# A change to a kernel

A Trainium2 kernel in raw Bass. Each change is traced through the code before it is run; then its result is given, and at the end why.

## The inputs

From the reference program:

~~~python
kernel_name = 'mk_recurrent_d2_jaxref_r8_8f3f67'
~~~

The reference program's inputs, by name, type and shape:

~~~text
L0_attn_w: float32 [4, 512, 128]
L0_attn_Wq: float32 [128, 128]
L0_attn_Wk: float32 [128, 128]
L0_attn_Wv: float32 [128, 128]
L0_attn_Wr: float32 [128, 128]
L0_attn_u_bias: float32 [16, 8]
L0_attn_v_bias: float32 [16, 8]
L0_ffn_w_gate: int32 [384, 128]
L0_ffn_w_up: int32 [384, 128]
L0_ffn_w_down: int32 [128, 384]
L1_attn_Wqkv: float32 [384, 128]
L1_attn_bqkv: float32 [384]
L1_attn_Wproj: float32 [128, 128]
L1_attn_bproj: float32 [128]
L1_ffn_Wr: float32 [128, 8]
L1_ffn_Wi: float32 [8, 128, 128]
L1_ffn_Wo: float32 [8, 128, 128]
~~~

## The kernel

This version passes the check below. Parts that the changes do not touch are left out, as marked.

~~~python
from contextlib import ExitStack
import numpy as np
import concourse.bass as bass
from concourse import mybir
from concourse.alu_op_type import AluOpType as ALU
ACT = mybir.ActivationFunctionType
AX = mybir.AxisListType
F32 = mybir.dt.float32
BF16 = mybir.dt.bfloat16
F16 = mybir.dt.float16
I32 = mybir.dt.int32
P = 128
NB, L, D = 4, 512, 128
H, DH = 16, 8
TPB = L // P
T = NB * TPB
HID = 384
E_CNT, TOPK = 8, 2
SCALE = 1.0 / float(np.sqrt(np.float32(DH)))
DEQ = 1.0 / 127.0
EPS = 1e-5
# ... lines 22 to 28 stand in the diff
RAWC = TPB * WIN
CHUNKS = RAWC // L
AHEAD = 4
BD_RING = 3
GROUP = 2
T_LAG = 2
VS = 32
OW = 2 * (DH + 1)
WQ, WV, WK, WG, WU, WD, WI, WP, WQKV = 0, 1, 2, 3, 6, 9, 12, 20, 21
WBLOCKS = 24
QKVR = 3 * D + E_CNT
PV_DVE = 1
MOE_DVE = 4
RAW_ACT = (0, 1, 3)
def tables():
    freq = (1.0 / 10000.0 ** (np.arange(0, D, 2, dtype=np.float64) / D)).astype(np.float32).astype(np.float64)
    f = np.repeat(freq, 2)[:, None]
    odd = (np.arange(D) % 2)[:, None]
    def waves(pos):
        return np.where(odd, np.cos(f * pos), np.sin(f * pos))
    key = np.arange(L, dtype=np.float64)[None, :]
    place = np.zeros((D, 2 * L), np.float32)
    place[:, 0:L] = waves(key)
    place[:, L + 1:2 * L - 1] = waves(key[:, 0:L - 2] - (L - 1))
    tri = np.tile((np.arange(E_CNT)[None, :] < np.arange(E_CNT)[:, None]).astype(np.float32).reshape(1, -1), (P, 1))
    pick = np.zeros((P, OW), np.float32)
    for c in range(TPB):
        pick[c * VS:c * VS + OW] = np.eye(OW)
    return {"c_small": np.concatenate([np.eye(P, dtype=np.float32), tri, pick], 1), "c_place": place}
def window_pieces():
    pieces = [[] for _ in range(CHUNKS)]
# ... lines 60 to 69 left out
def build(nc, w, Wq, Wk, Wv, Wr, u_bias, v_bias, w_gate, w_up, w_down,
          Wqkv, bqkv, Wproj, bproj, Wr1, Wi, Wo, c_small, c_place, out):
    ctx = ExitStack()
    with ctx:
        def sb(name, shape, dt=F32):
            return ctx.enter_context(nc.sbuf_tensor(name, shape, dt))
        def sem(name):
            return ctx.enter_context(nc.semaphore(name))
        qv_parts = nc.dram_tensor("qv_parts", (NB, H, DH, SPLITS, L), BF16, kind="Internal").ap()
        qu_parts = nc.dram_tensor("qu_parts", (NB, H, DH, SPLITS, L), BF16, kind="Internal").ap()
        k_parts = nc.dram_tensor("k_parts", (NB, SPLITS, H, DH, SPLITS, L), BF16, kind="Internal").ap()
        rp_parts = nc.dram_tensor("rp_parts", (DH, SLOTS, H, 2 * L), BF16, kind="Internal").ap()
        l1_rows = nc.dram_tensor("l1_rows", (P, T - TPB, 3 * D), F32, kind="Internal").ap()
        windows = nc.dram_tensor("windows", (AHEAD, P, RAWC), F32, kind="Internal").ap()
# ... lines 84 to 107 left out
        o_all = sb("o_all", [P, T, H, DH + 1])
        rp_st = sb("rp_st", [P, H, 2 * L], BF16)
        qu_st = sb("qu_st", [P, 2, GROUP, L], BF16)
        qv_st = sb("qv_st", [P, 2, GROUP, L + 2], BF16)
        k_st = sb("k_st", [P, 2, GROUP, L], BF16)
        v_ext = sb("v_ext", [P, 2, TPB, H, VS])
        s_max = sb("s_max", [P, 8])
        arena = sb("arena", [P, 3 * NB * SPLITS * L // 2])
        parts = arena[:, :].bitcast(BF16).rearrange("p (a b s n) -> p a b s n", a=3, b=NB, s=SPLITS)
# ... lines 117 to 122 left out
        place = area(0, 2 * L)
        rp = area(2 * L, 2 * L)
        rp_split = area(4 * L, 3 * L).bitcast(BF16).rearrange("p (s n) -> p s n", s=SPLITS)
# ... lines 126 to 128 left out
                    turned_w_room]
        bd = [a.rearrange("p (i n) -> p i n", i=TPB) for a in bd_rooms]
        s_sb = area(2 * RAWC, 4, L)
        probT = arena[:, 0:2 * TPB * L].rearrange("p (a c n) -> p a c n", a=2, c=TPB)
        o_sb = arena[:, 2 * TPB * L:2 * TPB * L + 2 * L].rearrange("p (a n) -> p a n", a=2)
        bank = [ctx.enter_context(nc.psum_tensor(f"bank{i}", [P, 2, 512], F32)) for i in range(4)]
        def B(i):
            return bank[i // 2][:, i % 2, :]
        in_x = [sem(f"in_x{i}") for i in range(2)]
        in_wr, in_place, in_w0, in_wint, in_w1, in_small, in_bias, in_b1 = (
            sem(n) for n in ("in_wr", "in_place", "in_w0", "in_wint", "in_w1", "in_small", "in_bias", "in_b1"))
        block = ctx.enter_context(nc.Block())
        S = {}
        def s_(name):
            if name not in S:
                S[name] = sem(name)
            return S[name]
        names = ["cast", "dve_self", "sd", "xn_ready", "turned_a", "evac_v", "evac_a", "proj", "part1", "rest", "part2",
                 "part3_p", "part3_v", "aggr", "init", "v_zero", "rp_done", "rp_out", "rp_split", "rp_moved",
                 "turned_w", "evac_w", "evac_w2", "w16", "vt", "v_out", "v_ext", "x_high", "x_low",
                 "gu", "up", "th", "hg", "hT", "down", "th2", "ffn_ready",
                 "raw_done", "raw_act", "raw_dve", "scored", "summed", "shifted", "turned", "exped", "pvd", "o_out", "picked", "o_evac",
                 "qk", "x2_ready", "sd2", "xn2", "turned_b", "evac_b", "qkvd", "qkvb",
                 "wcd", "wcb", "moed", "moes", "lmax", "lexp", "pmax", "pexp", "attn", "attnT", "attnTs", "pj",
                 "spilled", "l1_in", "logits", "dots_old", "dots_new", "dots_dve", "dots_sum", "moe_gated", "xn3_a", "xn3_v",
                 "gth", "fin", "stored", "pool_order", "bias_rows", "product_used", "product", "probs",
                 "den", "gate_over", "gated", "moe_own", "moe_part", "offset", "gate"]
        for n in names:
            s_(n)
# ... lines 158 to 163 stand in the diff
        xr = w.rearrange("b (i p) c -> p (b i) c", p=P)
        outr = out.rearrange("b (i p) c -> p (b i) c", p=P)
        FILLS = 5
        dve_fills, act_fills = (1, 3), (0, 2, 4)
        TURNS = 6
        turn_bank = (0, 1, 6, 7, 0, 1)
        def turn_blocks(k):
            return range(WG + 4 * k, min(WG + 4 * k + 4, WBLOCKS))
        def after_part3(eng, n):
            eng.wait_ge(S["part3_v" if n % 2 else "part3_p"], n // 2 + 1)
        def after_fill(eng, f):
            if f in dve_fills:
                eng.wait_ge(S["evac_v"], dve_fills.index(f) + 1)
            else:
                eng.wait_ge(S["evac_a"], act_fills.index(f) + 1)
        def by_act(g):
            return g % CHUNKS in RAW_ACT
        def raw_bank(g):
            return B(4 + g % 2)
        act_chunks = [0]
        for g in range(PAIRS * CHUNKS):
            act_chunks.append(act_chunks[-1] + by_act(g))
        def after_raw_out(eng, g):
            if by_act(g):
                eng.wait_ge(S["raw_act"], act_chunks[g + 1])
            else:
                eng.wait_ge(S["raw_dve"], g + 1 - act_chunks[g + 1])
        def raw_spot(g):
            n, c = divmod(g, CHUNKS)
# ... lines 193 to 230 left out
        two = spare[:, 0:2 * NB * TPB * H].rearrange("p (n m x) -> p n m x", n=NB, m=2)
# ... lines 232 to 238 left out
            shape = [P, len(range(NB)[n]), len(range(NB)[m]), TPB, D]
            if shape[1] == 1:
                a = l1[:, n.start, :, 0:D].unsqueeze(1).to_broadcast([P] + shape[2:])
                return eng.tensor_tensor(dots[:, n.start, m], a, l1[:, m, :, D:2 * D], ALU.mult).then_inc(out, 1)
            b = l1[:, m.start, :, D:2 * D].unsqueeze(1).to_broadcast([P, shape[1]] + shape[3:])
            return eng.tensor_tensor(dots[:, n, m.start], l1[:, n, :, 0:D], b, ALU.mult).then_inc(out, 1)
        def value_product(eng, i, n):
            return eng.tensor_tensor(pv[:, i, n].rearrange("p m (h d) -> p m h d", h=H),
                                     sc[:, n, :, i * H:(i + 1) * H].unsqueeze(3).to_broadcast([P, NB, H, DH]),
                                     l1[:, :, i, 2 * D:].rearrange("p m (h d) -> p m h d", h=H), ALU.mult)
        BIASES = QKVR + D
        bias_room = w_int[:, :, :].rearrange("p a n -> p (a n)").bitcast(BF16)
        bias_split = [bias_room[:, k * BIASES:(k + 1) * BIASES] for k in range(SPLITS)]
        bias_rows = bias_room[:, SPLITS * BIASES:(SPLITS + 1) * BIASES]
        ones_rows = bias_room[:, (SPLITS + 1) * BIASES:(SPLITS + 1) * BIASES + P]
        @block.sync
        def _(sp):
            sp.dma_start(wr_nat, Wr).then_inc(in_wr, 16)
            sp.dma_start(w_nat[:, WQ, :], Wq).then_inc(in_w0, 16)
            sp.dma_start(w_nat[:, WV, :], Wv).then_inc(in_w0, 16)
            sp.dma_start(w_nat[:, WK, :], Wk).then_inc(in_w0, 16)
            sp.dma_start(x[:, 0:8, :], xr[:, 0:8, :]).then_inc(in_x[0], 16)
            sp.dma_start(place, c_place).then_inc(in_place, 16)
            sp.dma_start(x[:, 8:16, :], xr[:, 8:16, :]).then_inc(in_x[1], 16)
            sp.dma_start(w_nat[:, WI:WI + E_CNT, :], Wi.rearrange("e d h -> d e h")).then_inc(in_w1, 16)
            sp.dma_start(w_nat[:, WP, :], Wproj).then_inc(in_w1, 16)
            sp.dma_start(w_nat[:, WQKV:WQKV + 3, :], Wqkv.rearrange("(k p) c -> p k c", p=P)).then_inc(in_w1, 16)
            sp.dma_start(wT[:, WBLOCKS * D:], Wr1).then_inc(in_w1, 16)
            sp.dma_start(wo1[:, :, :], Wo.rearrange("e h d -> h e d")).then_inc(in_w1, 16)
# ... lines 268 to 277 stand in the diff
                for kind, scr in enumerate((qv_parts, qu_parts, k_parts)):
                    after_part3(sp, 3 * b + kind)
                    for r in range(SPLITS if kind == 2 else 1):
                        rows = (scr[b, r] if kind == 2 else scr[b]).rearrange("h d s n -> (h d) s n")
                        sp.dma_start(rows[:, 0:SPLITS - r], parts[:, kind, b, r:SPLITS]).then_inc(parts_out[b], 16)
                        if r:
                            sp.dma_start(rows[:, SPLITS - r:SPLITS], parts[:, kind, b, 0:r]).then_inc(parts_out[b], 16)
            def load_qv(g):
                b, h = divmod(GROUP * g, H)
                if h == 0:
# ... lines 288 to 307 stand in the diff
                after_raw_out(sp, CHUNKS * n + CHUNKS - 2)
                after_raw_out(sp, CHUNKS * n + CHUNKS - 1)
                if n >= AHEAD:
                    sp.wait_ge(window_in[(n - AHEAD) % BD_RING], 16 * ((n - AHEAD) // BD_RING + 1))
                sp.dma_start(windows[n % AHEAD], raw_sb[:, n % 2, :]).then_inc(window_out[n % 2], 16)
            def load_window(n):
                sp.wait_ge(window_out[n % 2], 16 * (n // 2 + 1))
                if n == 0:
                    for b in range(NB):
                        sp.wait_ge(parts_out[b], 16 * PARTS_OUT)
                if n == 2:
                    sp.wait_ge(S["turned_w"], TURNS)
                if n >= BD_RING:
                    sp.wait_ge(S["summed"], TPB * (n - BD_RING + 1))
                at = windows[n % AHEAD]
                sp.dma_start(bd[n % BD_RING], bass.AP(at.tensor, at.offset + P - 1, [[RAWC - 1, P], [WIN, TPB], [1, L]]))\
                    .then_inc(window_in[n % BD_RING], 16)
            store_parts(0)
            store_parts(1)
            load_qv(0)
            load_qv(1)
            load_quk(0)
            store_parts(2)
            store_parts(3)
            for n in range(AHEAD):
                store_window(n)
                if n % GROUP == 1:
                    load_qv((n + 3) // GROUP)
                if n >= 2:
                    load_window(n - 2)
            load_quk(1)
            def store_l1(b):
                sp.wait_ge(S["qkvb"], TPB * (b + 1))
                sp.dma_start(l1_rows[:, TPB * b:TPB * b + TPB, :], qkv_st[:, :, 0:3 * D]).then_inc(S["spilled"], 16)
            def load_l1():
                for half in range(2):
                    sp.wait_ge(window_out[half], 16 * PAIRS // 2)
                sp.wait_ge(S["spilled"], 16 * (NB - 1))
                sp.dma_start(l1[:, 0:NB - 1].rearrange("p n i c -> p (n i c)"),
                             l1_rows.rearrange("p t c -> p (t c)")).then_inc(S["l1_in"], 16)
            for n in range(PAIRS):
                b, at = l1_step(n)
                if at == 11:
                    store_l1(b)
                if n % GROUP == 0 and n + 2 * GROUP <= PAIRS and n >= GROUP:
                    load_quk(n // GROUP + 1)
                if n + 2 < PAIRS:
                    load_window(n + 2)
                if n + AHEAD < PAIRS:
                    store_window(n + AHEAD)
                if n % GROUP == 1 and n + AHEAD + 3 < PAIRS:
                    load_qv((n + AHEAD + 3) // GROUP)
            load_l1()
            for i in range(TPB):
                sp.wait_ge(S["fin"], i + 1)
                sp.dma_start(group(outr, i), group(x, i)).then_inc(S["stored"], 16)
            sp.wait_ge(S["stored"], 16 * TPB)
        @block.gpsimd
# ... lines 366 to 372 stand in the diff
            def done(ins):
                order[0] += 1
                ins.then_inc(S["pool_order"], 1)
                pool.wait_ge(S["pool_order"], order[0])
            pool.wait_ge(in_wint, 48)
            for k in range(3):
                pool.tensor_copy(w_nat[:, WG + 3 * k:WG + 3 * k + 3, :], w_int[:, 3 * k:3 * k + 3, :]).then_inc(S["cast"], 1)
            for k in range(2):
                cols = slice(k * L, k * L + L)
                pool.wait_ge(S["rp_out"], k + 1)
                done(pool.tensor_copy(rp_split[:, 0, cols], rp[:, cols]))
                done(pool.tensor_tensor(rp[:, cols], rp[:, cols], rp_split[:, 0, cols], ALU.subtract))
                done(pool.tensor_copy(rp_split[:, 1, cols], rp[:, cols]))
                pool.tensor_tensor(rp_split[:, 2, cols], rp[:, cols], rp_split[:, 1, cols], ALU.subtract)\
                    .then_inc(S["rp_split"], 1)
            for n in range(0, 3 * NB, 2):
                pool.wait_ge(S["part2"], n + 1)
                pool.tensor_tensor(parts[:, n % 3, n // 3, 2, :], rests[n % 5], parts[:, n % 3, n // 3, 1, :],
                                   ALU.subtract).then_inc(S["part3_p"], 1)
            pool.wait_ge(S["part3_v"], 3 * NB // 2)
            pool.wait_ge(S["part3_p"], 3 * NB // 2)
            for b in range(NB):
                cols = slice(b * L, (b + 1) * L)
# ... lines 396 to 402 stand in the diff
            done(pool.memset(zero, 0.0))
            for k in range(SPLITS):
                zeros = zero[:, 0:1].to_broadcast([P, BIASES])
                done(pool.tensor_tensor(bias_split[k], b_row[:, :], zeros, ALU.add))
                if k < SPLITS - 1:
                    done(pool.tensor_tensor(b_row[:, :], b_row[:, :], bias_split[k], ALU.subtract))
                row = slice(32 * k, 32 * k + 1)
                done(pool.tensor_tensor(bias_rows[row, :], bias_split[k][row, :], zeros[row, :], ALU.add))
            pool.memset(ones_rows, 1.0).then_inc(S["bias_rows"], 1)
            for half in range(2):
                pool.memset(v_ext[:, half].rearrange("p c h d -> p (c h d)"), 0.0).then_inc(S["v_zero"], 1)
            pool.wait_ge(S["v_zero"], 2)
            for odd in range(2):
                at = odd * (DH + 1) + DH
                for half in range(2):
                    pool.memset(v_ext[:, half, :, odd::2, at:at + 1], 1.0).then_inc(S["v_zero"], 1)
            def spread_values(b):
                pool.wait_ge(S["v_out"], b + 1)
                if b >= 2:
                    pool.wait_ge(S["pvd"], (b - 1) * H)
                for odd in range(2):
                    at = odd * (DH + 1)
                    pool.tensor_copy(v_ext[:, b % 2, :, odd::2, at:at + DH],
                                     o_all[:, TPB * b:TPB * b + TPB, odd::2, 0:DH]).then_inc(S["v_ext"], 1)
            pool.wait_ge(S["v_zero"], 6)
            spread_values(0)
            def shift(U):
                pool.wait_ge(S["summed"], U + 1)
                pool.tensor_scalar(s_sb[:, U % 4, :], s_sb[:, U % 4, :], -1.0, s_max[:, U % 8:U % 8 + 1],
                                   ALU.mult, ALU.add).then_inc(S["shifted"], 1)
            def heads(a):
                return a.rearrange("p t (h d) -> p t h d", h=H)
            def gate_over(b, lo, hi):
                f = heads(batch(ffn, b)[:, lo:hi])
                pool.wait_ge(S["den"], b + 1)
                pool.wait_ge(S["ffn_ready"], b + 1)
                done(pool.tensor_tensor(f, f, den[:, lo:hi].unsqueeze(3).to_broadcast([P, hi - lo, H, DH]), ALU.mult))
                pool.tensor_tensor(f, f, batch(o_all, b)[:, lo:hi, :, 0:DH], ALU.mult).then_inc(S["gate_over"], 1)
            def normed(b, i):
                t = TPB * b + i
                pool.wait_ge(S["offset"], b + 1)
                pool.tensor_scalar(xn[:, t, :], x[:, t, :], rstd[:, t:t + 1], offset[:, t:t + 1],
                                   ALU.mult, ALU.add).then_inc(S["xn2"], 1)
            def expert_sum(b, i):
                k = TPB * b + i
                tmp = gated_room(b, i)
                pool.wait_ge(S["gated"], k + 1)
                done(pool.tensor_tensor(tmp[:, 0:2 * D], tmp[:, 0:2 * D], tmp[:, 2 * D:4 * D], ALU.add))
                done(pool.tensor_tensor(tmp[:, 0:D], tmp[:, 0:D], tmp[:, D:2 * D], ALU.add))
                pool.wait_ge(S["moe_own"], k + 1)
                pool.tensor_tensor(moe[:, k, :], moe[:, k, :], tmp[:, 0:D], ALU.add).then_inc(S["moe_part"], 1)
            for n in range(PAIRS):
                b, at = l1_step(n)
                for i in range(TPB):
                    shift(TPB * n + i)
                    if i == 0 and n % H == 4 and n // H + 1 < NB:
                        spread_values(n // H + 1)
                    if at == 2 and i == 1:
                        gate_over(b, 0, TPB)
                    if at == 4:
                        normed(b, i)
                    if (at, i) in ((11, 2), (13, 0), (14, 2), (15, 2)):
                        expert_sum(b, {11: 0, 13: 1, 14: 2, 15: 3}[at])
            last = NB - 1
            gate_over(last, 2, TPB)
            pool.wait_ge(S["l1_in"], 16)
            pool.wait_ge(S["o_evac"], PAIRS // 2)
            old = slice(0, last)
            for n in range(last):
                dot_products(pool, S["dots_old"], slice(n, n + 1), old)
            pool.wait_ge(S["qkvb"], T)
            dot_products(pool, S["dots_new"], old, slice(last, NB))
            def value_products(i):
                pool.wait_ge(S["probs"], 1)
                for n in range(NB - PV_DVE):
                    ins = value_product(pool, i, n)
                ins.then_inc(S["product"], 1)
            for i in range(TPB):
                value_products(i)
                expert_sum(last, i)
        @block.scalar
        def _(act):
            act.dma_start(small[:, :], c_small).then_inc(in_small, 16)
            act.dma_start(vb_col[:, :], v_bias.rearrange("h (d o) -> (h d) o", o=1)).then_inc(in_bias, 16)
            act.dma_start(ub_col[:, :], u_bias.rearrange("h (d o) -> (h d) o", o=1)).then_inc(in_bias, 16)
            act.dma_start(w_int[:, 0:3, :], w_gate.rearrange("(k p) c -> p k c", p=P)).then_inc(in_wint, 16)
            act.dma_start(w_int[:, 3:6, :], w_up.rearrange("(k p) c -> p k c", p=P)).then_inc(in_wint, 16)
            act.dma_start(w_int[:, 6:9, :], w_down.rearrange("d (k h) -> d k h", k=3)).then_inc(in_wint, 16)
            act.wait_ge(S["turned_a"], 1)
            act.activation(wT_all[:, 0:L], B(0), ACT.Copy).then_inc(S["evac_a"], 1)
# ... lines 493 to 499 stand in the diff
                act.wait_ge(S["turned_a"], f + 1)
                act.activation(xnT[:, (f - 1) * L:f * L], B(f), ACT.Copy).then_inc(S["evac_a"], 1)
            def x_high(b):
                cols = slice(b * L, (b + 1) * L)
                after_fill(act, b + 1)
                act.wait_ge(S["turned_a"], FILLS)
                act.activation(x16[:, b, 0], xnT[:, cols], ACT.Copy).then_inc(S["x_high"], 1)
            def part1(n):
                b, kind = n // 3, n % 3
                act.wait_ge(S["proj"], 2 * b + (1 if kind < 2 else 2))
                src = B(2 * b + (kind == 2))
                if kind < 2:
                    act.activation(parts[:, kind, b, 0, :], src, ACT.Identity,
                                   bias=(vb_col, ub_col)[kind][:, 0:1]).then_inc(S["part1"], 1)
                else:
                    act.activation(parts[:, kind, b, 0, :], src, ACT.Copy).then_inc(S["part1"], 1)
            def part2(n):
                act.wait_ge(S["rest"], n + 1)
                act.activation(parts[:, n % 3, n // 3, 1, :], rests[n % 5], ACT.Copy).then_inc(S["part2"], 1)
            act.wait_ge(in_bias, 32)
            for n in range(3 * NB + 2):
                if n < 3 * NB:
                    part1(n)
                if n >= 2:
                    part2(n - 2)
            for k in range(2):
                act.wait_ge(S["turned_w"], k + 1)
                act.activation(wT[:, WG * D + k * L:WG * D + (k + 1) * L], B(turn_bank[k]), ACT.Copy).then_inc(S["evac_w"], 1)
            act.wait_ge(S["evac_w"], 2)
            act.activation(w16, wT[:, WG * D:(WG + 6) * D], ACT.Copy).then_inc(S["w16"], 1)
            for b in range(NB):
                act.wait_ge(S["vt"], b + 1)
                act.activation(o_all[:, TPB * b:TPB * b + TPB, :, 0:DH],
# ... lines 533 to 547 left out
            def raw_out(g):
                act.wait_ge(S["raw_done"], g + 1)
                n, c = divmod(g, CHUNKS)
# ... lines 551 to 556 left out
            for g in range(AHEAD * CHUNKS):
# ... lines 558 to 602 left out
            for n in range(PAIRS):
                for i in range(TPB):
                    U = TPB * n + i
                    for part in ((i,) if i < TPB - 1 else (i, i + 1)):
                        if n + AHEAD < PAIRS and by_act((n + AHEAD) * CHUNKS + part):
                            raw_out((n + AHEAD) * CHUNKS + part)
# ... lines 609 to 632 left out
            for back in range(T_LAG, 0, -1):
                exponentials(TPB * PAIRS - back)
            output_out(PAIRS - 1)
# ... lines 636 to 644 left out
            act.wait_ge(window_out[1], 16 * PAIRS // 2)
# ... lines 646 to 662 left out
        def _(dve):
# ... lines 664 to 697 left out
                                                   in1=parts[:, kind, b, 0, :], op0=ALU.add, op1=ALU.subtract)
                else:
                    ins = dve.tensor_tensor(rests[n % 5], src, parts[:, kind, b, 0, :], ALU.subtract)
                ins.then_inc(S["rest"], 1)
                if n % 2 == 0 and n >= 4:
                    part3(n - 3)
            part3(3 * NB - 3)
            part3(3 * NB - 1)
            for k in range(2, TURNS):
                dve.wait_ge(S["turned_w"], k + 1)
                n = len(turn_blocks(k)) * D
                dve.tensor_copy(wT[:, WG * D + k * L:WG * D + k * L + n], B(turn_bank[k])[:, 0:n]).then_inc(S["evac_w2"], 1)
            def hidden_gate(j):
                dve.wait_ge(S["th"], j + 1)
                dve.scalar_tensor_tensor(out=hg, in0=th, scalar=1.0, in1=B(7),
                                         op0=ALU.add, op1=ALU.mult).then_inc(S["hg"], 1)
            def hidden_up(j):
                dve.wait_ge(S["up"], j + 1)
                dve.wait_ge(S["hg"], j + 1)
                dve.tensor_tensor(hidden[:, j % 3, :], B(7), hg, ALU.mult).then_inc(S["hT"], 1)
            def ffn_out(b):
                dve.wait_ge(S["th2"], b + 1)
                dve.scalar_tensor_tensor(out=ffn[:, 4 * b:4 * b + 4, :].rearrange("p t c -> p (t c)"), in0=th,
                                         scalar=1.0, in1=B(7), op0=ALU.add, op1=ALU.mult).then_inc(S["ffn_ready"], 1)
            dve.wait_ge(S["part3_p"], 3 * NB // 2)
            dve.wait_ge(S["part3_v"], 3 * NB // 2)
            def raw_out(g):
                n = g // CHUNKS
                dve.wait_ge(S["raw_done"], g + 1)
# ... lines 727 to 736 stand in the diff
                if i == 0:
                    dve.wait_ge(window_in[n % BD_RING], 16 * (n // BD_RING + 1))
                if U >= 4:
                    dve.wait_ge(S["turned"], U - 3)
                dve.tensor_tensor_reduce(s_sb[:, U % 4, :], B(U % 2), bd[n % BD_RING][:, i, :], -1.0, BIG, ALU.add, ALU.min,
                                         s_max[:, U % 8:U % 8 + 1]).then_inc(S["summed"], 1)
            def outputs(g):
                b, h = 2 * g // H, 2 * g % H
                dve.wait_ge(S["picked"], g + 1)
                dve.tensor_copy(o_all[:, TPB * b:TPB * b + TPB, h:h + 2, :].rearrange("p t h d -> p t (h d)"),
                                B(7)[:, 0:TPB * OW].rearrange("p (t c) -> p t c", t=TPB)).then_inc(S["o_evac"], 1)
            def mark(ins):
                c[0] += 1
                ins.then_inc(S["qk"], 1)
                return c[0]
            def after(k):
                dve.wait_ge(S["qk"], k)
            def heads(a):
                return a.rearrange("p t (h d) -> p t h d", h=H)
            def denominators(b):
                dve.wait_ge(S["o_evac"], (b + 1) * H // 2)
                dve.reciprocal(den, batch(o_all, b)[:, :, :, DH]).then_inc(S["den"], 1)
            def result0(b, lo, hi):
                t = slice(TPB * b + lo, TPB * b + hi)
                return mark(dve.scalar_tensor_tensor(out=x[:, t], in0=ffn[:, t], scalar=DEQ ** 3 / 4, in1=x[:, t],
                                                     op0=ALU.mult, op1=ALU.add))
            def spreads(b, lo, hi, summed):
                after(summed)
                for t in range(TPB * b + lo, TPB * b + hi):
# ... lines 766 to 808 left out
                k = TPB * b + i
                m = moe[:, k, :]
                dve.wait_ge(S["gate"], b + 1)
                dve.wait_ge(S["moed"], 2 * k + 1)
                link(dve.tensor_scalar(m, src[:, 0:D], gate[:, i, 0:1], None, ALU.mult))
                for e in range(1, MOE_DVE):
                    ins = dve.scalar_tensor_tensor(out=m, in0=src[:, e * D:(e + 1) * D], scalar=gate[:, i, e:e + 1], in1=m,
                                                   op0=ALU.mult, op1=ALU.add)
                    if e < MOE_DVE - 1:
                        link(ins)
                ins.then_inc(S["moe_own"], 1)
            def moe_gate(b):
                dve.wait_ge(S["gth"], b + 1)
                m = batch(moe, b)
                dve.scalar_tensor_tensor(out=m, in0=th_moe(b), scalar=1.0, in1=m, op0=ALU.add, op1=ALU.mult)\
                    .then_inc(S["moe_gated"], 1)
            for n in range(PAIRS):
                for i in range(TPB):
                    U = TPB * n + i
                    for part in ((i,) if i < TPB - 1 else (i, i + 1)):
                        if n + AHEAD < PAIRS and not by_act((n + AHEAD) * CHUNKS + part):
                            raw_out((n + AHEAD) * CHUNKS + part)
                    add_scores(U)
                    b, k = ffn_step(n)
                    if i == 1 and k is not None and k < 3:
                        hidden_gate(3 * b + k)
                    if i == 3 and k == 3:
                        ffn_out(b)
                    if i == 3 and k is not None and k < 3:
# ... lines 838 to 843 stand in the diff
                    if at == 2 and i == 0:
                        denominators(b)
                    if at == 3 and i == 0:
                        dve.wait_ge(S["gate_over"], b + 1)
                        summed = result0(b, 0, TPB)
                    if at == 3 and i == 1:
                        spread = spreads(b, 0, TPB, summed)
                    if at == 3 and i == 2:
                        after(variances(b, 0, TPB, spread))
                        dve.sem_inc(S["x2_ready"], 1)
                    if at == 4 and i == 0:
                        norm_factors(b)
                    if at == 9 and i == 3:
                        ranked = router_max(b)
                    if at == 10 and i == 1:
                        router_gate(b, ranked)
                    if (at, i) in ((10, 3), (12, 1), (13, 1), (14, 3)):
                        experts(b, {10: 0, 12: 1, 13: 2, 14: 3}[at], B(7))
            last = NB - 1
            outputs(PAIRS // 2 - 1)
            denominators(last)
            f = heads(ffn[:, T - TPB:T - 2])
            dve.wait_ge(S["den"], NB)
            link(dve.tensor_tensor(f, f, den[:, 0:2].unsqueeze(3).to_broadcast([P, 2, H, DH]), ALU.mult))
            link(dve.tensor_tensor(f, f, o_all[:, T - TPB:T - 2, :, 0:DH], ALU.mult))
            summed = result0(last, 0, 2)
            dve.wait_ge(S["gate_over"], NB)
            summed2 = result0(last, 2, TPB)
            spread = spreads(last, 0, 2, summed)
# ... lines 873 to 878 left out
            def old_sums(n):
                dve.wait_ge(S["dots_old"], n + 1)
                dot_sums(sc[:, n, 0:last, :].rearrange("p m x -> p (m x)"),
                         dots[:, n, 0:last].rearrange("p m i (h d) -> p (m i h) d", d=DH))
# ... lines 883 to 892 left out
            dot_products(dve, S["dots_dve"], slice(last, NB), slice(0, NB))
            dve.wait_ge(S["dots_dve"], 1)
            dot_sums(sc[:, last].rearrange("p m x -> p (m x)"), dots[:, last].rearrange("p m i (h d) -> p (m i h) d", d=DH))
            dve.wait_ge(S["dots_new"], 1)
            for n in range(last):
                dot_sums(sc[:, n, last, :], dots[:, n, last].rearrange("p i (h d) -> p (i h) d", d=DH))
# ... lines 899 to 934 left out
        def _(pe):
# ... lines 936 to 943 left out
            for k in range(2):
                pe.matmul(B(5 + k), wrT, place[:, k * L:(k + 1) * L], start=True, stop=True).then_inc(S["rp_done"], 1)
# ... lines 946 to 955 left out
                        after_fill(pe, f)
                    after_fill(pe, b + 1)
                    pe.matmul(B(f), wT[:, blk * D:(blk + 1) * D], xnT[:, b * L:(b + 1) * L],
                              start=True, stop=True).then_inc(S["proj"], 1)
            def turn_weights(k):
                for j, blk in enumerate(turn_blocks(k)):
                    ins = pe.transpose(B(turn_bank[k])[:, j * P:(j + 1) * P], w_nat[:, blk, :], ident)
                ins.then_inc(S["turned_w"], 1)
            pe.wait_ge(S["cast"], 3)
            pe.wait_ge(in_w1, 80)
            for k in range(2):
                pe.wait_ge(S["rest"], 2 + k)
                turn_weights(k)
            for b in range(NB):
                pe.wait_ge(S["rest"], (5, 6, 8, 9)[b])
                for i in range(TPB):
                    t = TPB * b + i
                    ins = pe.matmul(B(2 + b)[:, i * D:(i + 1) * D], xnT[:, t * P:(t + 1) * P], wT[:, WV * D:(WV + 1) * D],
                                    start=True, stop=True)
                ins.then_inc(S["vt"], 1)
            for k in range(2, TURNS):
                if k < 4:
                    pe.wait_ge(S["rest"], (11, 12)[k - 2])
                else:
                    pe.wait_ge(S["evac_w"], k - 3)
                turn_weights(k)
            def raw(g):
                n, c = divmod(g, CHUNKS)
# ... lines 984 to 990 stand in the diff
                if g >= 2:
                    after_raw_out(pe, g - 2)
                for at, width, q, e in PIECES[c]:
                    ins = pe.matmul(raw_bank(g)[:, at:at + width], qv_st[0:ROWS, slot, n % GROUP, q:q + P], rp_st[0:ROWS, h, e:e + width],
                                    start=True, stop=True)
                ins.then_inc(S["raw_done"], 1)
            def gate(j):
                b, k = divmod(j, 3)
                if k == 0 and b >= 1:
                    pe.wait_ge(S["ffn_ready"], b)
                elif k:
                    pe.wait_ge(S["hT"], j)
                for part in range(2):
                    ins = pe.matmul(B(7), w16[:, k * D:(k + 1) * D], x16[:, b, part],
                                    start=(part == 0), stop=(part == 1))
                ins.then_inc(S["gu"], 1)
            def up(j):
                b, k = divmod(j, 3)
                pe.wait_ge(S["hg"], j + 1)
                for part in range(2):
                    ins = pe.matmul(B(7), w16[:, (3 + k) * D:(4 + k) * D], x16[:, b, part],
                                    start=(part == 0), stop=(part == 1))
                ins.then_inc(S["up"], 1)
            def down(b):
                pe.wait_ge(S["hT"], 3 * b + 3)
                for i in range(TPB):
                    for k in range(3):
                        ins = pe.matmul(B(7)[:, i * P:(i + 1) * P], hidden[:, k, i * P:(i + 1) * P],
                                        wT[:, (WD + k) * D:(WD + k + 1) * D], start=(k == 0), stop=(k == 2))
                ins.then_inc(S["down"], 1)
            pe.wait_ge(S["w16"], 1)
            pe.wait_ge(S["x_low"], NB)
# ... lines 1023 to 1036 stand in the diff
                          k_st[0:ROWS, slot, n % GROUP, :],
                          start=True, stop=True).then_inc(S["scored"], 1)
            def transpose(U):
                pe.wait_ge(S["shifted"], U + 1)
                if U >= 2:
                    pe.wait_ge(S["exped"], U - 1)
                for c in range(TPB):
                    ins = pe.transpose(B(2 + U % 2)[:, c * P:(c + 1) * P], s_sb[:, U % 4, c * P:(c + 1) * P], ident)
                ins.then_inc(S["turned"], 1)
            def values(n):
                b, h = divmod(n, H)
                if h == 0:
                    pe.wait_ge(S["v_ext"], 2 * b + 2)
                pe.wait_ge(S["exped"], TPB * n + TPB)
                if n % 2 == 0 and n >= 2:
                    pe.wait_ge(S["o_out"], n // 2)
                for c in range(TPB):
                    ins = pe.matmul(B(6)[c * VS:(c + 1) * VS, :], v_ext[:, b % 2, c, h, :], probT[:, n % 2, c, :],
                                    start=(n % 2 == 0), stop=(n % 2 == 1))
                ins.then_inc(S["pvd"], 1)
            def after_bank7(n):
                b, at = divmod(n, H)
                if b == 0:
                    if at in (3, 5, 7):
                        pe.wait_ge(S["hT"], at // 2)
                    if at == 9:
                        pe.wait_ge(S["ffn_ready"], 1)
                    if at == 11:
                        pe.wait_ge(S["wcb"], 2)
# ... lines 1066 to 1155 left out
            for n in range(PAIRS):
                for i in range(TPB):
                    U = TPB * n + i
                    for part in ((i,) if i < TPB - 1 else (i, i + 1)):
                        if n + AHEAD < PAIRS:
                            raw((n + AHEAD) * CHUNKS + part)
# ... lines 1162 to 1188 left out
            for back in range(T_LAG, 0, -1):
                transpose(TPB * PAIRS - back)
            values(PAIRS - 1)
            collect(PAIRS // 2 - 1)
# ... lines 1193 to 1199 left out
            for i in range(TPB):
                for half in range(2):
# ... lines 1202 to 1205 left out
                    if bk == 7:
                        pe.wait_ge(S["o_evac"], PAIRS // 2)
# ... lines 1208 to 1250 left out
~~~

## The check

Each version is built for the chip and then run in the instruction-level simulator with its race detector on. The run must end, and the outputs must be finite and agree with the reference within bounds. A version can fail by a data race, a semaphore race, a deadlock, NaN or inf, wrong values, a read of memory that it has not written, or a refusal by the build. The simulator fills memory that was never written with NaN and refuses most reads of bytes that still belong to an earlier tile.

## Change 1, to the kernel above

~~~diff
--- before.py
+++ after.py
@@ -22,7 +22,8 @@
 BIG = 1e30
 SPLITS = 3
 SLOTS = 2 * SPLITS - 1
-ROWS = SPLITS * SPLITS * DH
+TERM = SPLITS * DH
+ROWS = 2 * 32 + TERM
 PARTS_OUT = 2 + 2 * SPLITS - 1
 PAIRS = NB * H
 WIN = L + P
@@ -158,6 +159,8 @@
         parts_out = [sem(f"parts_out{b}") for b in range(NB)]
         ld_rp = [sem(f"ld_rp{i}") for i in range(2)]
         ld_qv = [sem(f"ld_qv{i}") for i in range(2)]
+        qv_spread = [sem(f"qv_spread{i}") for i in range(2)]
+        qu_spread = [sem(f"qu_spread{i}") for i in range(2)]
         ld_quk = [sem(f"ld_quk{i}") for i in range(2)]
         window_out = [sem(f"window_out{i}") for i in range(2)]
         window_in = [sem(f"window_in{i}") for i in range(BD_RING)]
@@ -268,10 +271,11 @@
             sp.wait_ge(S["rp_split"], 2)
             for s in range(SLOTS):
                 sp.dma_start(rp_parts[:, s].rearrange("d h n -> h d n"), rp_split[:, s % 3, :]).then_inc(S["rp_moved"], 16)
+            sp.wait_ge(S["init"], 6)
             sp.wait_ge(S["rp_moved"], 16 * SLOTS)
             for k, (lo, hi) in enumerate(((0, 3), (3, H))):
                 for r in range(SPLITS):
-                    rows = slice(r * SPLITS * DH, (r + 1) * SPLITS * DH)
+                    rows = slice(32 * r, 32 * r + TERM)
                     sp.dma_start(rp_st[rows, lo:hi, :].rearrange("a h n -> a (h n)"),
                                  rp_parts[:, r:r + 3, lo:hi].rearrange("d s h n -> d s (h n)")).then_inc(ld_rp[k], 16)
             def store_parts(b):
@@ -288,20 +292,22 @@
                     sp.wait_ge(parts_out[b], 16 * PARTS_OUT)
                 if g >= 2:
                     sp.wait_ge(S["raw_done"], CHUNKS * GROUP * (g - 1))
-                for r in range(SPLITS):
-                    rows = slice(r * SPLITS * DH, (r + 1) * SPLITS * DH)
-                    sp.dma_start(qv_st[rows, g % 2, :, 0:L],
-                                 qv_parts[b, h:h + GROUP].rearrange("h d s n -> (d s) h n")).then_inc(ld_qv[g % 2], 16)
+                if g >= 2:
+                    sp.wait_ge(qv_spread[g % 2], 2 * (g // 2))
+                sp.dma_start(qv_st[0:TERM, g % 2, :, 0:L],
+                             qv_parts[b, h:h + GROUP].rearrange("h d s n -> (d s) h n")).then_inc(ld_qv[g % 2], 16)
             def load_quk(g):
                 b, h = divmod(GROUP * g, H)
                 if h == 0:
                     sp.wait_ge(parts_out[b], 16 * PARTS_OUT)
                 if g >= 2:
                     sp.wait_ge(S["scored"], TPB * GROUP * (g - 1))
+                if g >= 2:
+                    sp.wait_ge(qu_spread[g % 2], 2 * (g // 2))
+                sp.dma_start(qu_st[0:TERM, g % 2],
+                             qu_parts[b, h:h + GROUP].rearrange("h d s n -> (d s) h n")).then_inc(ld_quk[g % 2], 16)
                 for r in range(SPLITS):
-                    rows = slice(r * SPLITS * DH, (r + 1) * SPLITS * DH)
-                    sp.dma_start(qu_st[rows, g % 2],
-                                 qu_parts[b, h:h + GROUP].rearrange("h d s n -> (d s) h n")).then_inc(ld_quk[g % 2], 16)
+                    rows = slice(32 * r, 32 * r + TERM)
                     sp.dma_start(k_st[rows, g % 2],
                                  k_parts[b, r, h:h + GROUP].rearrange("h d s n -> (d s) h n")).then_inc(ld_quk[g % 2], 16)
             def store_window(n):
@@ -366,7 +372,9 @@
         def _(pool):
             pool.memset(eps_col[:, :], EPS).then_inc(S["init"], 1)
             pool.memset(b_row[:, 3 * D:QKVR], 0.0).then_inc(S["init"], 1)
-            pool.memset(qv_st[:, :, :, L:], 0.0).then_inc(S["init"], 1)
+            for place in (qv_st, qu_st, k_st):
+                pool.memset(place[:, :, :, :], 0.0).then_inc(S["init"], 1)
+            pool.memset(rp_st[:, :, :].rearrange("p h n -> p (h n)").bitcast(F32), 0.0).then_inc(S["init"], 1)
             pool.dma_start(b_row[:, 0:3 * D], bqkv.partition_broadcast(P)).then_inc(in_b1, 16)
             pool.dma_start(b_row[:, QKVR:], bproj.partition_broadcast(P)).then_inc(in_b1, 16)
             order = [0]
@@ -396,7 +404,7 @@
                 pool.wait_ge(S["x_high"], b + 1)
                 pool.tensor_tensor(x16[:, b, 1], xnT[:, cols], x16[:, b, 0], ALU.subtract).then_inc(S["x_low"], 1)
             pool.wait_ge(in_b1, 32)
-            pool.wait_ge(S["init"], 3)
+            pool.wait_ge(S["init"], 6)
             pool.wait_ge(S["cast"], 3)
             zero = ones_rows
             done(pool.memset(bias_rows, 0.0))
@@ -493,7 +501,7 @@
             for k in range(2):
                 act.wait_ge(S["rp_done"], k + 1)
                 act.activation(rp[:, k * L:(k + 1) * L], B(5 + k), ACT.Copy).then_inc(S["rp_out"], 1)
-            act.wait_ge(S["init"], 3)
+            act.wait_ge(S["init"], 6)
             act.wait_ge(S["aggr"], T)
             act.activation(rstd[:, :], mean_var[:, :, 1], ACT.Sqrt, bias=eps_col[:, 0:1]).then_inc(S["sd"], 1)
             for f in act_fills[1:]:
@@ -727,10 +735,25 @@
                 if n >= 2:
                     dve.wait_ge(window_out[n % 2], 16 * (n // 2))
                 dve.tensor_copy(raw_spot(g), raw_bank(g)).then_inc(S["raw_dve"], 1)
+            def spread_qv(g):
+                slot = g % 2
+                dve.wait_ge(ld_qv[slot], 16 * (g // 2 + 1))
+                for r in range(1, SPLITS):
+                    dve.tensor_copy(qv_st[32 * r:32 * r + TERM, slot], qv_st[0:TERM, slot]).then_inc(qv_spread[slot], 1)
+            def spread_qu(g):
+                slot = g % 2
+                dve.wait_ge(ld_quk[slot], 16 * (SPLITS + 1) * (g // 2 + 1))
+                for r in range(1, SPLITS):
+                    dve.tensor_copy(qu_st[32 * r:32 * r + TERM, slot], qu_st[0:TERM, slot]).then_inc(qu_spread[slot], 1)
             dve.wait_ge(S["rp_moved"], 16 * SLOTS)
+            spread_qv(0)
+            spread_qv(1)
             for g in range(AHEAD * CHUNKS):
                 if not by_act(g):
                     raw_out(g)
+                if g == AHEAD * CHUNKS - CHUNKS:
+                    spread_qv(2)
+            spread_qu(0)
             def add_scores(U):
                 n, i = divmod(U, TPB)
                 dve.wait_ge(S["scored"], U + 1)
@@ -838,6 +861,10 @@
                         hidden_up(3 * b + k)
                     if i == TPB - 1 and n % 2 == 1 and n >= 3:
                         outputs(n // 2 - 1)
+                    if i == 2 and n % GROUP == 1 and n + AHEAD + 1 < PAIRS:
+                        spread_qv((n + AHEAD + 1) // GROUP)
+                    if i == 3 and n % GROUP == 1 and n + 1 < PAIRS:
+                        spread_qu(n // GROUP + 1)
                     b, at = l1_step(n)
                     if at == 1 and i == 2 and b >= 1:
                         moe_gate(b - 1)
@@ -984,7 +1011,7 @@
                 h = n % H
                 slot = n // GROUP % 2
                 if c == 0 and n % GROUP == 0:
-                    pe.wait_ge(ld_qv[slot], 16 * SPLITS * (n // (2 * GROUP) + 1))
+                    pe.wait_ge(qv_spread[slot], 2 * (n // (2 * GROUP) + 1))
                 if c == 0:
                     if n in (0, 3):
                         pe.wait_ge(ld_rp[n // 3], 48)
@@ -1023,14 +1050,15 @@
             pe.wait_ge(S["v_out"], NB)
             pe.wait_ge(S["evac_w2"], TURNS - 2)
             pe.wait_ge(S["rp_moved"], 16 * SLOTS)
-            pe.wait_ge(S["init"], 3)
+            pe.wait_ge(S["init"], 6)
             for g in range(AHEAD * CHUNKS):
                 raw(g)
             def scores(U):
                 n, i = divmod(U, TPB)
                 slot = n // GROUP % 2
                 if i == 0 and n % GROUP == 0:
-                    pe.wait_ge(ld_quk[slot], 32 * SPLITS * (n // (2 * GROUP) + 1))
+                    pe.wait_ge(qu_spread[slot], 2 * (n // (2 * GROUP) + 1))
+                    pe.wait_ge(ld_quk[slot], 16 * (SPLITS + 1) * (n // (2 * GROUP) + 1))
                 if U >= 2:
                     pe.wait_ge(S["summed"], U - 1)
                 pe.matmul(B(U % 2), qu_st[0:ROWS, slot, n % GROUP, i * P:(i + 1) * P],
~~~

### Trace

1. The diff, hunk by hunk.
 - Constants: `TERM` = 3*8 = 24, and `ROWS` goes from 72 to 88.
 - Semaphores: four new ones, `qv_spread[2]` and `qu_spread[2]`.
 - SP, `rp_st`: a wait on `init` 6, and row blocks at 32*r.
 - SP, `load_qv`: one DMA into rows 0:24, plus a wait on `qv_spread`.
 - SP, `load_quk`: one qu DMA and three k DMAs at 32*r, plus a wait on `qu_spread`.
 - Pool: whole-buffer memsets of `qv_st`, `qu_st`, `k_st` and `rp_st`; `init` now reaches 6.
 - Pool, ACT and PE: `init` waits go from 3 to 6.
 - DVE: `spread_qv` and `spread_qu` copy rows 0:24 to 32:56 and 64:88, in the prologue and in the main loop.
 - PE: `raw` waits on `qv_spread`; `scores` waits on `qu_spread` and on `ld_quk` in units of 64.

2. Constants. H = 16, so PAIRS = 64 with 32 groups. WIN = 640, RAWC = 2560 and CHUNKS = 5. The matmuls read rows 0:88. Rows 0:24, 32:56 and 64:88 carry terms; 24:32 and 56:64 are gaps. Could a gap row be unwritten or nonzero? The Pool memsets cover all 128 partitions of all four buffers, and no later write names a gap row. The contraction adds 0*0 there. In the three blocks the q rows are identical, and the rp and k rows carry r as before in the same (d s) order, so the sum keeps its terms.

3. `init` count. Pool increments for eps_col, b_row, three loop memsets and rp_st: 1+1+3+1 = 6. Every printed wait asks for 6. These memsets come first on Pool with no wait ahead of them, so 6 is always reached. The loop variable `place` is local to the Pool function, whose printed body does not use the outer `place`; PE's function still sees the outer one. The rp_st view is 16*1024 bf16 viewed as 8192 fp32 words, a whole number.

4. Can a memset race a load? SP executes `sp.wait_ge(S["init"], 6)` before the rp_st DMAs, and every load_qv and load_quk is later in SP's program. DVE's copies wait on semaphores of those DMAs, so they follow too. PE waits on `init` 6 itself before `raw(0)`. Closed.

5. Columns L and L+1 of `qv_st`. The DMA writes only 0:L, while the DVE copy reads all 514 columns. Columns 512 and 513 of rows 0:24 hold the memset's zeros, ordered as in step 4, so the copy spreads zeros. No unwritten read.

6. qv counts. Load g adds 16 to `ld_qv[g%2]`, and DVE waits 16*(g//2+1): 16 for g=0, 32 for g=2, 256 for g=31. Each spread adds 2. PE waits 2*(n//4+1): n=0 gives 2, n=4 gives 4, n=62 gives 32. These agree with g=0, 2 and 31. Can load g=2 overwrite rows 0:24 while DVE reads them for g=0? SP waits for `qv_spread[0]` >= 2, both copies done. Can DVE overwrite rows 32:88 while PE reads group 0? SP waits `raw_done` >= 10 before the DMA, and DVE waits for that DMA. The same chain stops increments of load g+2 from satisfying the wait of g. The Trainium skill says only the full 16 means a DMA's data landed; each wait asks for the full amount.

7. quk counts. One load gives (1+3)*16 = 64. DVE and PE both wait 64*(g//2+1). g=2 is issued after `scored` >= 8 and `qu_spread[0]` >= 2. That covers PE's reads of qu and k and DVE's reads of rows 0:24. PE waits qu_spread 2, 4, ..., 32, matching. Closed.

8. Prologue order, searched for a cycle. DVE runs `spread_qv(0)` and `spread_qv(1)`, needing SP's loads 0 and 1. SP needs store_parts(0) and (1), hence part3; DVE has already waited for all of part3. Both loads issue. DVE then handles raw chunks 2, 4, 7, 9, 12, 14, and at g=15 runs `spread_qv(2)`. SP issues `load_qv(2)` after store_window(1), which needs chunks through 9, and after raw_done 10. Chunk 9 is before g=15 on DVE, so it proceeds. load_qv(3) needs raw_done 20 and qv_spread[1] >= 2, already met. `spread_qu(0)` needs load_quk(0), issued before store_parts(2). No cycle.

9. Main loop, qv. PE's raw(20) (pair 4) at iteration 0 needs spread_qv(2), done in the prologue. Pair 6 at PE iteration n=2 needs group 3, spread by DVE at n=1, i=2: (1+5)//2 = 3. Group 4 is spread at n=3, i=2; SP loads it at n=1, (1+7)//2 = 4, after store_window(5), whose last chunk 29 leaves DVE at n=1, i=3. A middle trip, n=31: group 18, loaded at SP n=29. Last: DVE n=57 gives 31 with 62 < 64; SP n=55 gives 31 with 62 < 64. The guards match.

10. Main loop, qu. Group 1 is spread at n=1, i=3 and used by pair 2. Group 2 is loaded at SP n=2 and spread at DVE n=3, i=3. SP reaches iteration 2 once chunk 29 is out and window 3 is loaded, both possible before DVE n=3, i=3. Last: SP n=60 loads 31; DVE n=61 spreads 31; pair 62 uses it.

11. Could PE block on `qu_spread` ahead of work that DVE needs first? DVE spreads group 1 after add_scores(7) and after raw_out(29). If PE issued scores(8) before raw(29), both would stall. The PE loop's scores call is left out. The printed parts show a raw at each U while `n + AHEAD < PAIRS`, and a tail that finishes transposes, lagging by T_LAG, but no scores, which fits scores(U) inside iteration U. Then scores(8) comes after everything DVE needs through iteration 7. This cannot be closed entirely from the printed lines. `store_l1` on SP, waiting for `qkvb` at at == 11, likewise depends on unseen placement; no printed line makes it circular.

12. Legality of the copies. `dve.tensor_copy` has one SBUF input at partition 0 and an output at 32 or 64, 24 partitions, inside one quadrant each. The Trainium skill's "VectorE" page ties the hang to two SBUF tensor inputs in different quadrants; here there is one. Input and output bytes are disjoint, so the 2-port overlap hazard does not arise. The two copies share a source and write different rows, so neither reads what the other wrote. PE operands start at partition 0 with 88 rows, both sides alike.

13. DMA shapes. rows slices have 24 partitions, as before; rp source (8,3,·) against 24 rows is unchanged in size. SBUF-side dim 0 is the partition and later dims stay in the row. No SBUF growth; four semaphores are added to roughly 150, under the 256 on the core, of which some are reserved.

14. Weighing. No race, miscount or unwritten read follows from the printed code. The riskiest new access is DVE writing rows 32:88 of a slot that PE read two groups before; it is closed by SP's `raw_done` / `scored` waits before the DMA on which DVE waits. What remains is a possible stall if the unseen PE loop issues scores ahead. The forecast is a pass.

Verdict before the run: it passes the check (chance of passing: 83 in 100).

### Result

The version passed the check. It also gave the right result on a Trainium2 chip.

## Why change 1 passed

A near version failed with a data race:

~~~text
RaceCondition: Serialization hazard (Pool instruction with Q7 core 2 writing SBUF partitions 32-47 then Pool instruction with Q7 core 0 writing SBUF partitions 32-47): the earlier instruction is Pool instruction #53 and engine Pool is only synchronized with Pool instructions through #51 when the current instruction issues; two Q7 cores both reading, or both writing, the same 16 SBUF partitions at the same time can corrupt data and hang the Pool engine (seen on trn2 hardware). Make the Pool engine wait for the earlier instruction's completion before it issues the current one.
Earlier instruction:
[cut]
~~~

From that version to this one:

~~~diff
--- before.py
+++ after.py
@@ -433,12 +433,6 @@
                     pool.tensor_copy(v_ext[:, b % 2, :, odd::2, at:at + DH],
                                      o_all[:, TPB * b:TPB * b + TPB, odd::2, 0:DH]).then_inc(S["v_ext"], 1)
-            def spread_qu(g):
-                slot = g % 2
-                pool.wait_ge(ld_quk[slot], 16 * (SPLITS + 1) * (g // 2 + 1))
-                for r in range(1, SPLITS):
-                    pool.tensor_copy(qu_st[32 * r:32 * r + TERM, slot], qu_st[0:TERM, slot]).then_inc(qu_spread[slot], 1)
             pool.wait_ge(S["v_zero"], 6)
             spread_values(0)
-            spread_qu(0)
             def shift(U):
                 pool.wait_ge(S["summed"], U + 1)
@@ -474,6 +468,4 @@
                     if at == 2 and i == 1:
                         gate_over(b, 0, TPB)
-                    if i == 3 and n % GROUP == 1 and n + 1 < PAIRS:
-                        spread_qu(n // GROUP + 1)
                     if at == 4:
                         normed(b, i)
@@ -749,4 +741,9 @@
                 for r in range(1, SPLITS):
                     dve.tensor_copy(qv_st[32 * r:32 * r + TERM, slot], qv_st[0:TERM, slot]).then_inc(qv_spread[slot], 1)
+            def spread_qu(g):
+                slot = g % 2
+                dve.wait_ge(ld_quk[slot], 16 * (SPLITS + 1) * (g // 2 + 1))
+                for r in range(1, SPLITS):
+                    dve.tensor_copy(qu_st[32 * r:32 * r + TERM, slot], qu_st[0:TERM, slot]).then_inc(qu_spread[slot], 1)
             dve.wait_ge(S["rp_moved"], 16 * SLOTS)
             spread_qv(0)
@@ -757,4 +754,5 @@
                 if g == AHEAD * CHUNKS - CHUNKS:
                     spread_qv(2)
+            spread_qu(0)
             def add_scores(U):
                 n, i = divmod(U, TPB)
@@ -866,4 +864,6 @@
                     if i == 2 and n % GROUP == 1 and n + AHEAD + 1 < PAIRS:
                         spread_qv((n + AHEAD + 1) // GROUP)
+                    if i == 3 and n % GROUP == 1 and n + 1 < PAIRS:
+                        spread_qu(n // GROUP + 1)
                     b, at = l1_step(n)
                     if at == 1 and i == 2 and b >= 1:
~~~

The riskiest new work is the set of partition-shifted copies `qu_st[32 * r:32 * r + TERM, slot]` from `qu_st[0:TERM, slot]`. Here `dve.tensor_copy` does them, so no Q7 core touches those rows at a shifted start. Pool's own accesses to the spread buffers are the opening memsets. These start at partition 0 and are ordered ahead by `sp.wait_ge(S["init"], 6)`, the DMA and the `ld_quk` wait.

The near version ran the same copies on Pool. Its message gives the deciding rule: two Q7 cores must not both read or both write the same 16 partitions at once. Cores count from the operand's start partition. A 128-partition write puts core 2 on 32-47, while a write starting at 32 puts core 0 there.

The reported instruction #53 is likely the second copy of `spread_values(0)`, and the current one the `r = 1` copy of `spread_qu(0)`. Pool was synchronized only through #51, which fits `pool.wait_ge(S["v_zero"], 6)` followed by two unawaited copies. The wait on `ld_quk` covers DMAs, not these two unawaited Pool copies. The skill page on GPSIMD likewise says consecutive Pool instructions are no barrier between cores.

Pool's older shifted writes, `bias_rows[row, :]`, stand inside `done(...)`, which waits for completion.

The trace in hindsight. The forecast was right. Steps 6, 7 and 12 decided it: load and spread counts, slot reuse, and single-input DVE copies. Step 2 noted that the Pool memsets cover all 128 partitions, but no step asked which Q7 cores a Pool copy at a shifted start would use; that is the near version's hazard.

Step 13 is false in "roughly 150": the printed semaphores number 119 before the change (94 in `names`, 10 input, 15 in other lists) and 123 after.

The other recounted values hold: `ld_qv` 256, `ld_quk` 64 per load, spreads 32, chunk 29, group 31. Step 11 rested on the left-out `scores` call and guessed its place. The result settles that doubt about a stall, and the one about `store_l1`, since the run ended in the simulator and on the chip.

To carry over. When partition-shifted copies are placed on Pool or moved off it, compare each operand's start partition with those of neighbouring Pool instructions. Where the starts differ and the 16-partition blocks that both read or both write overlap, look for a Pool wait from which the earlier instruction's completion follows, or an explicit Pool drain; the near version's DMA wait on `ld_quk` was not one.
